# A change to a kernel

A Trainium2 kernel in raw Bass. Each change is traced through the code before it is run; then its result is given, and at the end why.

## The inputs

From the reference program:

~~~python
kernel_name = 'mk_xattn_seq_d1_seqx_r2_879c67'
_drawn_inputs = setup_inputs
def setup_inputs(seed: int=0):
    np.random.seed(seed)
    _w = jnp.asarray
    def _rec_inputs():
        import jax
        import jax.numpy as jnp
        _rk = jax.random.key(seed)
        x = 7.22e-05 + 1 * jax.random.normal(jax.random.fold_in(_rk, 1), (32, 256, 1024), jnp.float32)
        _lenS = 256 - jax.random.randint(jax.random.fold_in(_rk, 7), (32,), 0, max(1, 256 // 4) + 1, jnp.int32)
        _lenS2 = 256 - jax.random.randint(jax.random.fold_in(_rk, 8), (32,), 0, max(1, 256 // 4) + 1, jnp.int32)
        _ctx_2048P = jax.random.normal(jax.random.fold_in(_rk, 11), (32, 16, 1024), jnp.float32)
        _ctx_2048c = jax.random.dirichlet(jax.random.fold_in(_rk, 511), 0.3 * jnp.ones((16,), jnp.float32), (32, 256))
        _ctx_2048t = jnp.einsum('bsk,bkd->bsd', _ctx_2048c, _ctx_2048P)
        _ctx_2048t = _ctx_2048t * jax.lax.rsqrt(jnp.mean(jnp.square(_ctx_2048t)) + 1e-12) * 0.953939
        ctx_2048 = 4.13588e-05 + 0.999923 * (_ctx_2048t + 0.3 * jax.random.normal(jax.random.fold_in(_rk, 611), (32, 256, 1024), jnp.float32))
        return (x, ctx_2048)
    x, ctx_2048 = _rec_inputs()
    def _L0_xattn_setup():
        import jax, jax.numpy as jnp
        import numpy as np
        B, C, N = (8, 256, 1024)
        key = jax.random.key(seed)
        ks = jax.random.split(key, 7)
        s = 1.0 / np.sqrt(C)
        return {'x': jax.random.normal(ks[0], (B, C, N), dtype=jnp.float32), 'y': jax.random.normal(ks[1], (B, C, N), dtype=jnp.float32), 'w_qk': jax.random.normal(ks[2], (C, C), dtype=jnp.float32) * s, 'w_v': jax.random.normal(ks[3], (C, C), dtype=jnp.float32) * s, 'b_v': jax.random.normal(ks[4], (C,), dtype=jnp.float32) * s, 'w_t': jax.random.normal(ks[5], (C, C), dtype=jnp.float32) * s, 'b_t': jax.random.normal(ks[6], (C,), dtype=jnp.float32) * s}
    _L0_xattn_all = _L0_xattn_setup()
    _L0_xattn_in = {k: v for k, v in _L0_xattn_all.items() if k in ('w_qk', 'w_v', 'b_v', 'w_t', 'b_t')}
    del _L0_xattn_all
    return {'x': x, 'ctx_2048': ctx_2048, 'L0_xattn_w_qk': _L0_xattn_in['w_qk'], 'L0_xattn_w_v': _L0_xattn_in['w_v'], 'L0_xattn_b_v': _L0_xattn_in['b_v'], 'L0_xattn_w_t': _L0_xattn_in['w_t'], 'L0_xattn_b_t': _L0_xattn_in['b_t']}
def setup_inputs(seed=0):
    import zlib
    import numpy as np
    out = dict(_drawn_inputs(seed))
    spreads = {}
    factors = {}
    for name, (base, spread) in spreads.items():
        noise = np.random.default_rng([zlib.crc32(name.encode()), seed]).standard_normal(out[name].shape)
        drawn = base * np.exp(spread * noise) if base else spread * noise
        out[name] = jnp.asarray(drawn.astype(out[name].dtype))
    for name, factor in factors.items():
        out[name] = (out[name] * factor).astype(out[name].dtype)
    return out
~~~

## The kernel

This version passes the check below. Parts that the changes do not touch are left out, as marked.

~~~python
import concourse.bass as bass
from concourse import mybir
from concourse.alu_op_type import AluOpType as ALU
from contextlib import ExitStack
FP32 = mybir.dt.float32
FP32R = mybir.dt.float32r
ACT = mybir.ActivationFunctionType
AX = mybir.AxisListType
P = 128
Q = 32
BANK = 512
EPS = 1e-07
BIG = 3.0e38
WARM = 4
DMA = 16
Y_A11, Y_A12, Y_A22, Y_S1, Y_S2, Y_S3, Y_S4 = range(7)
B_11, B_N22, B_N21, B_T1, B_T2N, B_T4, B_T3 = range(7)
EV_S1, EV_U2, EV_U3, EV_S5 = range(4)
T_1, T_2N, T_4, T_3 = range(4)
def xattn_kernel(nc: bass.Bass, x: bass.AP, y: bass.AP, w_qk: bass.AP, w_v: bass.AP, b_v: bass.AP,
                 w_t_T: bass.AP, b_t: bass.AP, out: bass.AP):
    B, C, N = x.shape
    KT = C // P
    NT = N // P
    NP = NT // 2
    NH = N // BANK
    def by_channel(ap):
        return ap.rearrange("(k p) n -> p k n", p=P)
# ... lines 29 to 32 left out
    with ctx:
        def sb(name, shape, dt=FP32):
            return ctx.enter_context(nc.sbuf_tensor(name, shape, dt))
        def sem(name):
            return ctx.enter_context(nc.semaphore(name))
        g_hi, g_lo = sb("g_hi", [P, KT, C], FP32R), sb("g_lo", [P, KT, C], FP32R)
        hnT_hi, hnT_lo = sb("hnT_hi", [P, KT, C], FP32R), sb("hnT_lo", [P, KT, C], FP32R)
        wtT_hi, wtT_lo = sb("wtT_hi", [P, KT, C], FP32R), sb("wtT_lo", [P, KT, C], FP32R)
        bv_sb, bt_sb = sb("bv_sb", [P, KT]), sb("bt_sb", [P, KT])
        eps_wb, bias, neg_bias = sb("eps_wb", [P, KT]), sb("bias", [P, KT]), sb("neg_bias", [P, KT])
        same_row = sb("same_row", [P, P])
        zeros = sb("zeros", [P, C])
        x_sb = [sb(f"x_sb{i}", [P, KT, N]) for i in range(2)]
        x_hi = [sb(f"x_hi{i}", [P, KT, N], FP32R) for i in range(2)]
        x_lo = [sb(f"x_lo{i}", [P, KT, N], FP32R) for i in range(2)]
        y_raw = sb("y_raw", [P, 8, BANK])
        y_hi, y_lo = sb("y_hi", [P, 7, BANK], FP32R), sb("y_lo", [P, 7, BANK], FP32R)
        gx_hi, gx_lo = sb("gx_hi", [P, 7, BANK], FP32R), sb("gx_lo", [P, 7, BANK], FP32R)
        neg_b11 = sb("neg_b11", [P, BANK])
        ev = sb("ev", [P, 4, BANK])
        t_raw = ev
        z_hi, z_lo = sb("z_hi", [P, NT, C], FP32R), sb("z_lo", [P, NT, C], FP32R)
# ... lines 55 to 59 left out
        s_part, s_eps, s_inv = (sb(name, [P, N // Q]) for name in ("s_part", "s_eps", "s_inv"))
        neg_max, row_sum, row_inv = (sb(name, [P, NT]) for name in ("neg_max", "row_sum", "row_inv"))
        res = sb("res", [P, KT, N])
        wqk_sb = res[:, 0, 0:KT * C].rearrange("p (k c) -> p k c", k=KT)
        wv_sb = res[:, 0, KT * C:2 * KT * C].rearrange("p (k c) -> p k c", k=KT)
        wtT_sb = res[:, 1, 0:KT * C].rearrange("p (k c) -> p k c", k=KT)
        hnT = res[:, 1, KT * C:2 * KT * C].rearrange("p (k c) -> p k c", k=KT)
        pv = ctx.enter_context(nc.psum_tensor("pv", [P, KT, N], FP32))
        row_a = ctx.enter_context(nc.psum_tensor("row_a", [P, N], FP32))
        row_b = ctx.enter_context(nc.psum_tensor("row_b", [P, N], FP32))
        left, right = slice(0, BANK), slice(BANK, N)
        bank_a, bank_e = row_a[:, left], row_a[:, right]
        bank_c, bank_b = row_b[:, left], row_b[:, right]
        wqk_in, weights_in, y_in = sem("wqk_in"), sem("weights_in"), sem("y_in")
        x_in = [sem(f"x_in{kt}") for kt in range(KT)]
        out_stored = [sem(f"out_stored{mt}") for mt in range(KT)]
        same_row_made, zeros_made = sem("same_row_made"), sem("zeros_made")
        setup_mm, setup_dve = sem("setup_mm"), sem("setup_dve")
        g_done, z_done = sem("g_done"), sem("z_done")
        b_done, e_done, row_a_done, row_b_done = sem("b_done"), sem("e_done"), sem("row_a_done"), sem("row_b_done")
        pv_done, w_done, s_done = sem("pv_done"), sem("w_done"), sem("s_done")
        x_hi_done, y_hi_done, x_biased = sem("x_hi_done"), sem("y_hi_done"), sem("x_biased")
        neg_b11_made, gx_hi_done, t_hi_done = sem("neg_b11_made"), sem("gx_hi_done"), sem("t_hi_done")
        b_copied, e_copied = sem("b_copied"), sem("e_copied")
        exp_done, p_hi_done, z_hi_done = sem("exp_done"), sem("p_hi_done"), sem("z_hi_done")
        gx_lo_done, t_made = sem("gx_lo_done"), sem("t_made")
        max_done, inv_done = sem("max_done"), sem("inv_done")
        p_lo_done, z_lo_done, acc_done = sem("p_lo_done"), sem("z_lo_done"), sem("acc_done")
# ... lines 88 to 91 left out
        summed, t3_made, t_lo_done = sem("summed"), sem("t3_made"), sem("t_lo_done")
        block = ctx.enter_context(nc.Block())
        def run_batches(eng, first, second, middle, last):
            first(0)
            second(1)
            with eng.Fori(0, (B - 4) // 2) as i:
                middle(2 * i + 2, 0)
                middle(2 * i + 3, 1)
            middle(B - 2, 0)
            last(B - 1)
        @block.sync
        def _(sp):
            def load_x(b, par, kt):
                sp.dma_start(x_sb[par][:, kt, :], x_dram[b][:, kt, :]).then_inc(x_in[kt], DMA)
            def load_y(b):
                sp.dma_start(y_raw[:, 0, :], y_dram[b][:, 0, BANK:N]).then_inc(y_in, DMA)
                sp.dma_start(y_raw[:, 2:4, :], y_dram[b][:, 1, :].rearrange("p (h n) -> p h n", h=NH)
                             ).then_inc(y_in, DMA)
                sp.dma_start(y_raw[:, 1, :], y_dram[b][:, 0, 0:BANK]).then_inc(y_in, DMA)
            def store(b, mt):
                sp.wait_ge(out_ready, KT * b + mt + 1)
                sp.dma_start(out_dram[b][:, mt, :], res[:, mt, :]).then_inc(out_stored[mt], DMA)
            def batch(b, par, first=False, last=False):
                if not last:
                    sp.wait_ge(y_hi_done, NP * (b + 1))
                    sp.wait_ge(y_lo_done, NP * (b + 1))
                    load_y(b + 1)
                for t in range(KT):
                    if not first:
                        store(b - 1, t)
                    if not last:
                        load_x(b + 1, 1 - par, t)
# ... lines 124 to 136 left out
        def _(pool):
            def x_low(b, par, kt):
                pool.wait_ge(x_hi_done, KT * b + kt + 1)
                nc.gpsimd.tensor_tensor(x_lo[par][:, kt, :], x_sb[par][:, kt, :],
                                        x_hi[par][:, kt, :].bitcast(FP32), ALU.subtract).then_inc(x_lo_done, 1)
            def y_sums(b):
                pool.wait_ge(y_in, 3 * DMA * (b + 1))
                nc.gpsimd.tensor_tensor(y_raw[:, 4, :], y_raw[:, 0, :], y_raw[:, 3, :], ALU.add).then_inc(summed, 1)
                nc.gpsimd.tensor_tensor(y_raw[:, 6, :], y_raw[:, 0, :], y_raw[:, 1, :], ALU.add).then_inc(summed, 1)
                pool.wait_ge(summed, 4 * b + 1)
                nc.gpsimd.tensor_tensor(y_raw[:, 5, :], y_raw[:, 4, :], y_raw[:, 1, :], ALU.add).then_inc(summed, 1)
                pool.wait_ge(summed, 4 * b + 3)
                nc.gpsimd.tensor_tensor(y_raw[:, 7, :], y_raw[:, 5, :], y_raw[:, 2, :], ALU.add).then_inc(summed, 1)
            def y_low(b, t):
                cols = slice(t * P, (t + 1) * P)
                pool.wait_ge(y_hi_done, NP * b + t + 1)
                nc.gpsimd.tensor_tensor(y_lo[:, :, cols], y_raw[:, 1:8, cols], y_hi[:, :, cols].bitcast(FP32),
                                        ALU.subtract).then_inc(y_lo_done, 1)
            def t_three(b):
                pool.wait_ge(t_made, 3 * b + 2)
                nc.gpsimd.tensor_tensor(t_raw[:, T_3, :], neg_b11[:, :], t_raw[:, T_2N, :],
                                        ALU.subtract).then_inc(t3_made, 1)
            def t_low(b, h):
                pool.wait_ge(t_hi_done, 2 * b + h + 1)
                nc.gpsimd.tensor_tensor(gx_lo[:, 3 + 2 * h:5 + 2 * h, :], t_raw[:, 2 * h:2 * h + 2, :],
                                        gx_hi[:, 3 + 2 * h:5 + 2 * h, :].bitcast(FP32),
                                        ALU.subtract).then_inc(t_lo_done, 1)
            def batch(b, par, last=False):
                if not last:
                    y_sums(b + 1)
                    for t in range(NP - 1):
                        y_low(b + 1, t)
                        if t > 0:
                            x_low(b + 1, 1 - par, t - 1)
                    y_low(b + 1, NP - 1)
                    t_three(b + 1)
                    t_low(b + 1, 0)
                    t_low(b + 1, 1)
            nc.gpsimd.memset(same_row[:, :], 0.0).then_inc(same_row_made, 1)
            for q in range(P // Q):
                pool.wait_ge(same_row_made, q + 1)
                by_quadrant = same_row[:, :].rearrange("p (g i) -> p g i", i=Q)
                nc.gpsimd.affine_select(out=by_quadrant, in_=by_quadrant, compare_op=ALU.not_equal, fill=1.0,
                                        base=-Q * q, pattern=[[0, P // Q], [-1, Q]],
                                        channel_multiplier=1).then_inc(same_row_made, 1)
            x_low(0, 0, 0)
            y_sums(0)
            y_low(0, 0)
            t_three(0)
            t_low(0, 0)
            t_low(0, 1)
            for t in range(1, NP):
                y_low(0, t)
            run_batches(pool, lambda b: batch(b, 0), lambda b: batch(b, 1), batch,
                        lambda b: batch(b, 1, last=True))
        @block.scalar
        def _(act):
            def x_high(b, par, kt, early=False):
                act.wait_ge(x_in[kt], DMA * (b + 1))
                if not early:
                    act.wait_ge(w_done, KT * (b - 1))
                nc.scalar.activation(x_hi[par][:, kt, :], x_sb[par][:, kt, :], ACT.Copy).then_inc(x_hi_done, 1)
            def x_bias(b, par, kt):
                act.wait_ge(x_lo_done, KT * b + kt + 1)
                nc.scalar.activation(x_sb[par][:, kt, :], x_sb[par][:, kt, :], ACT.Identity,
                                     bias=bias[:, kt:kt + 1]).then_inc(x_biased, 1)
            def y_high(b, t, first=False):
                cols = slice(t * P, (t + 1) * P)
                act.wait_ge(summed, 4 * (b + 1))
                if not first:
                    act.wait_ge(row_b_done, NP * (b - 1) + t + 1)
                nc.scalar.activation(y_hi[:, :, cols], y_raw[:, 1:8, cols], ACT.Copy).then_inc(y_hi_done, 1)
            def gx_high(b, first=False):
                act.wait_ge(g_done, 4 * b + 1)
                if not first:
                    act.wait_ge(t3_made, b)
                nc.scalar.activation(neg_b11[:, :], row_b[:, left], ACT.Copy, scale=-1.0).then_inc(neg_b11_made, 1)
                nc.scalar.activation(gx_hi[:, B_11, :], row_b[:, left], ACT.Copy).then_inc(gx_hi_done, 1)
                act.wait_ge(g_done, 4 * b + 3)
                nc.scalar.activation(gx_hi[:, B_N22, :], row_a[:, left], ACT.Copy, scale=-1.0).then_inc(gx_hi_done, 1)
                act.wait_ge(g_done, 4 * b + 4)
                nc.scalar.activation(gx_hi[:, B_N21, :], row_a[:, right], ACT.Copy, scale=-1.0).then_inc(gx_hi_done, 1)
            def t_high(b, h):
                act.wait_ge(t_made, 3 * b + 2 + h)
                if h:
                    act.wait_ge(t3_made, b + 1)
                nc.scalar.activation(gx_hi[:, 3 + 2 * h:5 + 2 * h, :], t_raw[:, 2 * h:2 * h + 2, :],
                                     ACT.Copy).then_inc(t_hi_done, 1)
            def z_high(b, h):
                act.wait_ge(z_done, 2 * b + h + 1)
                src = (row_b, row_a)[h]
                nc.scalar.activation(z_hi[:, h * NP:(h + 1) * NP, :],
                                     src[:, :].rearrange("p (t o) -> p t o", t=NP), ACT.Copy).then_inc(z_hi_done, 1)
            def copy_b(b, t, n, to, scale):
                act.wait_ge(b_done, 3 * (NP * b + t) + n + 1)
                nc.scalar.activation(ev[:, to, :], bank_b, ACT.Copy, scale=scale).then_inc(b_copied, 1)
            def copy_e(b, t):
                act.wait_ge(e_done, NP * b + t + 1)
                nc.scalar.activation(ev[:, EV_S5, :], bank_e, ACT.Copy, scale=-1.0).then_inc(e_copied, 1)
            def exponent(b, t, r):
                j = 2 * t + r
                act.wait_ge(max_done, NT * b + j + 1)
                nc.scalar.activation(p_sb[r][:, :], p_sb[r][:, :], ACT.Exp, scale=-1.0,
                                     bias=neg_max[:, j:j + 1], accum_out=row_sum[:, j:j + 1]).then_inc(exp_done, 1)
            def p_high(b, t, r, first=False):
                j = 2 * t + r
                act.wait_ge(inv_done, NT * b + j + 1)
                if t > 0 or not first:
                    act.wait_ge(pv_done, NT * b + j - 1)
                nc.scalar.activation(p_hi[r][:, :], p_sb[r][:, :], ACT.Copy,
                                     scale=row_inv[:, j:j + 1]).then_inc(p_hi_done, 1)
            def pair(b, par, t, first=False, second=False, last=False):
                if t == 0:
                    act.wait_ge(t_lo_done, 2 * b + 1)
                copy_b(b, t, 0, EV_S1, -1.0)
                if t == 0:
                    copy_b(b, t, 1, EV_U2, -1.0)
                    act.wait_ge(t_lo_done, 2 * b + 2)
                    copy_e(b, t)
                elif t == 1:
                    copy_e(b, t)
                    copy_b(b, t, 1, EV_U2, -1.0)
                    p_high(b, t - 1, 1, first)
                else:
                    p_high(b, t - 1, 1, first)
                    copy_e(b, t)
                    copy_b(b, t, 1, EV_U2, -1.0)
                if t > 0 and not last:
                    y_high(b + 1, t - 1)
                copy_b(b, t, 2, EV_U3, 1.0)
                if t < 2:
                    x_bias(b, par, t)
                elif not last:
                    x_high(b + 1, 1 - par, t - 2, early=first)
                exponent(b, t, 0)
                exponent(b, t, 1)
                p_high(b, t, 0, first)
                if t == NP - 1:
                    p_high(b, t, 1, first)
            def batch(b, par, first=False, last=False):
                for t in range(NP):
                    pair(b, par, t, first, last=last)
                if not last:
                    y_high(b + 1, NP - 1)
                    gx_high(b + 1)
                    t_high(b + 1, 0)
                    t_high(b + 1, 1)
                    z_high(b + 1, 0)
                    z_high(b + 1, 1)
            with nc.allow_non_contiguous_dma(reason="256 biases, once"):
                act.dma_start(bv_sb[:, :], b_v.rearrange("(k p) -> p k", p=P)).then_inc(weights_in, DMA)
                act.dma_start(bt_sb[:, :], b_t.rearrange("(k p) -> p k", p=P)).then_inc(weights_in, DMA)
            for kt in range(KT):
                x_high(0, 0, kt, early=True)
            for t in range(1):
                y_high(0, t, first=True)
            gx_high(0, first=True)
            t_high(0, 0)
            t_high(0, 1)
            for t in range(1, NP):
                y_high(0, t, first=True)
            z_high(0, 0)
            z_high(0, 1)
            act.wait_ge(setup_dve, 7)
            run_batches(act, lambda b: batch(b, 0, first=True), lambda b: batch(b, 1), batch,
                        lambda b: batch(b, 1, last=True))
        @block.vector
        def _(dve):
            setup_steps = [0]
            def setup(ins):
                setup_steps[0] += 1
                ins.then_inc(setup_dve, 1)
                dve.wait_ge(setup_dve, setup_steps[0])
            def b_low(b, k, of, src, sign):
                dve.wait_ge(gx_hi_done, 3 * b + k + 1)
                hi = gx_hi[:, of, :].bitcast(FP32)
                if sign > 0:
                    nc.vector.tensor_tensor(gx_lo[:, of, :], src, hi, ALU.subtract).then_inc(gx_lo_done, 1)
                else:
                    nc.vector.scalar_tensor_tensor(out=gx_lo[:, of, :], in0=src, scalar=-1.0, in1=hi, op0=ALU.mult,
                                                   op1=ALU.subtract).then_inc(gx_lo_done, 1)
            def gx_parts(b):
                b_low(b, 0, B_11, row_b[:, left], 1)
                dve.wait_ge(neg_b11_made, b + 1)
                dve.wait_ge(g_done, 4 * b + 2)
                nc.vector.tensor_tensor(t_raw[:, T_1, :], row_b[:, right], neg_b11[:, :],
                                        ALU.add).then_inc(t_made, 1)
                dve.wait_ge(t_made, 3 * b + 1)
                dve.wait_ge(gx_hi_done, 3 * b + 2)
                nc.vector.tensor_tensor(t_raw[:, T_2N, :], t_raw[:, T_1, :], row_a[:, left],
                                        ALU.subtract).then_inc(t_made, 1)
                b_low(b, 1, B_N22, row_a[:, left], -1)
                dve.wait_ge(t_made, 3 * b + 2)
                dve.wait_ge(gx_hi_done, 3 * b + 3)
                nc.vector.scalar_tensor_tensor(out=t_raw[:, T_4, :], in0=row_a[:, right], scalar=-1.0,
                                               in1=t_raw[:, T_2N, :], op0=ALU.mult,
                                               op1=ALU.subtract).then_inc(t_made, 1)
                b_low(b, 2, B_N21, row_a[:, right], -1)
            def z_low(b, h):
                dve.wait_ge(z_hi_done, 2 * b + h + 1)
                rows = slice(h * NP, (h + 1) * NP)
                src = (row_b, row_a)[h]
                nc.vector.tensor_tensor(z_lo[:, rows, :], src[:, :].rearrange("p (t o) -> p t o", t=NP),
                                        z_hi[:, rows, :].bitcast(FP32), ALU.subtract).then_inc(z_lo_done, 1)
            def energy_out(b, t, r):
                j = 2 * t + r
                if r == 0:
                    dve.wait_ge(row_a_done, NP * b + t + 1)
                    dve.wait_ge(b_copied, 3 * (NP * b + t) + 2)
                else:
                    dve.wait_ge(row_b_done, NP * b + t + 1)
                    dve.wait_ge(b_copied, 3 * (NP * b + t) + 3)
                    dve.wait_ge(e_copied, NP * b + t + 1)
                if b > 0 or t > 0:
                    dve.wait_ge(acc_done, NT * b + j - 1)
                    dve.wait_ge(p_lo_done, NT * b + j - 1)
                nc.vector.tensor_tensor_reduce(out=p_sb[r][:, :], in0=(row_a, row_b)[r][:, :],
                                               in1=ev[:, 2 * r:2 * r + 2, :].rearrange("p k n -> p (k n)"),
                                               scale=1.0, scalar=BIG, op0=ALU.add, op1=ALU.min,
                                               accum_out=neg_max[:, j:j + 1]).then_inc(max_done, 1)
            def row_inverse(b, t, r):
                j = 2 * t + r
                dve.wait_ge(exp_done, NT * b + j + 1)
                nc.vector.reciprocal(row_inv[:, j:j + 1], row_sum[:, j:j + 1]).then_inc(inv_done, 1)
            def column_sum(b, t, r):
                j = 2 * t + r
                inv = row_inv[:, j:j + 1]
                dve.wait_ge(inv_done, NT * b + j + 1)
                if j == 0:
                    nc.vector.tensor_scalar(colsum[:, :], p_sb[r][:, :], inv, None, ALU.mult).then_inc(acc_done, 1)
                else:
                    dve.wait_ge(acc_done, NT * b + j)
                    nc.vector.scalar_tensor_tensor(out=colsum[:, :], in0=p_sb[r][:, :], scalar=inv,
                                                   in1=colsum[:, :], op0=ALU.mult,
                                                   op1=ALU.add).then_inc(acc_done, 1)
            def p_low(b, t, r):
                j = 2 * t + r
                dve.wait_ge(p_hi_done, NT * b + j + 1)
                nc.vector.scalar_tensor_tensor(out=p_lo[r][:, :], in0=p_sb[r][:, :], scalar=row_inv[:, j:j + 1],
                                               in1=p_hi[r][:, :].bitcast(FP32), op0=ALU.mult,
                                               op1=ALU.subtract).then_inc(p_lo_done, 1)
# ... lines 378 to 384 left out
            def col_inverse(b):
# ... lines 386 to 390 left out
                nc.vector.transpose(turn_buf[:, :].rearrange("p (t q) -> p t q", q=Q),
                                    s_inv[:, :].rearrange("p (t a) -> p t a", a=1)
                                    .to_broadcast([P, N // Q, Q])).then_inc(s_spread, 1)
            def scale(b, mt):
                dve.wait_ge(s_spread, b + 1)
                dve.wait_ge(pv_done, NT * (b + 1))
                nc.vector.scalar_tensor_tensor(out=pv[:, mt, :], in0=pv[:, mt, :], scalar=eps_wb[:, mt:mt + 1],
                                               in1=turn_buf[:, :], op0=ALU.add,
                                               op1=ALU.mult).then_inc(scaled, 1)
            def finish(b, mt):
                dve.wait_ge(w_done, KT * b + mt + 1)
                dve.wait_ge(x_biased, KT * b + mt + 1)
                if b > 0:
                    dve.wait_ge(out_stored[mt], DMA * b)
                nc.vector.scalar_tensor_tensor(out=res[:, mt, :], in0=pv[:, mt, :], scalar=neg_bias[:, mt:mt + 1],
                                               in1=x_sb[b % 2][:, mt, :], op0=ALU.max,
                                               op1=ALU.add).then_inc(out_ready, 1)
            def pair(b, t):
                if t == 0 and b > 0:
                    finish(b - 1, 0)
                energy_out(b, t, 0)
                energy_out(b, t, 1)
                row_inverse(b, t, 0)
                column_sum(b, t, 0)
                if t == 0 and b > 0:
                    finish(b - 1, 1)
                row_inverse(b, t, 1)
                column_sum(b, t, 1)
                p_low(b, t, 0)
                p_low(b, t, 1)
            def batch(b):
                for t in range(NP):
                    pair(b, t)
                turn(b)
                if b < B - 1:
                    gx_parts(b + 1)
                col_inverse(b)
                scale(b, 0)
                scale(b, 1)
                if b < B - 1:
                    z_low(b + 1, 0)
                    z_low(b + 1, 1)
            nc.vector.memset(zeros[:, :], 0.0).then_inc(zeros_made, 1)
            dve.wait_ge(setup_mm, 1)
            g_ps = pv[:, 0, 0:KT * C].rearrange("p (k c) -> p k c", k=KT)
            setup(nc.vector.tensor_copy(g_hi[:, :, :], g_ps))
            setup(nc.vector.tensor_tensor(g_lo[:, :, :], g_ps, g_hi[:, :, :].bitcast(FP32), ALU.subtract))
            dve.wait_ge(x_hi_done, KT)
            nc.vector.tensor_tensor(x_lo[0][:, KT - 1, :], x_sb[0][:, KT - 1, :],
                                    x_hi[0][:, KT - 1, :].bitcast(FP32), ALU.subtract).then_inc(x_lo_done, 1)
            gx_parts(0)
            dve.wait_ge(setup_mm, 2)
            h_ps = pv[:, 0, KT * C:2 * KT * C].rearrange("p (k c) -> p k c", k=KT)
            wb_ps = pv[:, 1, 0:KT]
            setup(nc.vector.tensor_scalar(hnT, h_ps, -1.0, None, ALU.mult))
            setup(nc.vector.tensor_copy(hnT_hi[:, :, :], hnT))
            setup(nc.vector.tensor_tensor(hnT_lo[:, :, :], hnT, hnT_hi[:, :, :].bitcast(FP32), ALU.subtract))
            setup(nc.vector.tensor_scalar(eps_wb[:, :], wb_ps, EPS, None, ALU.mult))
            dve.wait_ge(weights_in, 4 * DMA)
            setup(nc.vector.tensor_tensor(bias[:, :], bt_sb[:, :], wb_ps, ALU.subtract))
            setup(nc.vector.tensor_scalar(neg_bias[:, :], bias[:, :], -1.0, None, ALU.mult))
            setup(nc.vector.tensor_copy(wtT_hi[:, :, :], wtT_sb))
            setup(nc.vector.tensor_tensor(wtT_lo[:, :, :], wtT_sb, wtT_hi[:, :, :].bitcast(FP32), ALU.subtract))
            z_low(0, 0)
            z_low(0, 1)
            for b in range(B):
                batch(b)
            finish(B - 1, 0)
            finish(B - 1, 1)
        @block.tensor
        def _(pe):
            def cols_of(h):
                return slice(h * BANK, (h + 1) * BANK)
            def rows_of(tile):
                return slice(tile * P, (tile + 1) * P)
            def product(dst, t, ya, gb, start):
                for n, (a, g) in enumerate(((y_hi, gx_hi), (y_hi, gx_lo), (y_lo, gx_hi))):
                    last = nc.tensor.matmul(dst, a[:, ya, rows_of(t)], g[:, gb, :], start=start and n == 0,
                                            stop=n == 2, skip_group_check=not start)
                return last
            def p1(b, t):
                pe.wait_ge(y_lo_done, NP * b + t + 1)
                if t == 0:
                    pe.wait_ge(gx_lo_done, 3 * b + 1)
                    pe.wait_ge(z_lo_done, 2 * b + 1)
                else:
                    pe.wait_ge(max_done, NT * b + 2 * t)
                product(bank_b, t, Y_A11, B_11, True).then_inc(b_done, 1)
            def p6(b, t):
                if t == 0:
                    pe.wait_ge(t_lo_done, 2 * b + 1)
                pe.wait_ge(b_copied, 3 * (NP * b + t) + 1)
                product(bank_b, t, Y_S2, B_T2N, False).then_inc(b_done, 1)
            def p7(b, t):
                if t == 0:
                    pe.wait_ge(t_lo_done, 2 * b + 2)
                pe.wait_ge(b_copied, 3 * (NP * b + t) + 2)
                product(bank_b, t, Y_S3, B_T3, False).then_inc(b_done, 1)
            def p5(b, t):
                if t == 0:
                    pe.wait_ge(z_lo_done, 2 * b + 2)
                product(bank_e, t, Y_S1, B_T1, True).then_inc(e_done, 1)
            def p3(b, t):
                if t == 0:
                    pe.wait_ge(gx_lo_done, 3 * b + 3)
                pe.wait_ge(e_copied, NP * b + t + 1)
                return product(bank_e, t, Y_S4, B_N22, False)
            def p2(b, t):
                return product(bank_a, t, Y_A12, B_N21, True)
            def p4(b, t):
                product(bank_c, t, Y_A22, B_T4, True).then_inc(row_b_done, 1)
            def g_block(par, k):
                half, h, dst = ((0, 0, bank_c), (0, 1, bank_b), (1, 1, bank_a), (1, 0, bank_e))[k]
                for kt in range(KT):
                    for n, (g, v) in enumerate(((g_hi, x_hi), (g_lo, x_hi), (g_hi, x_lo))):
                        last = nc.tensor.matmul(dst, g[:, kt, rows_of(half)], v[par][:, kt, cols_of(h)],
                                                start=(kt == 0 and n == 0), stop=(kt == KT - 1 and n == 2))
                last.then_inc(g_done, 1)
            def z_half(par, h):
                dst = (row_b, row_a)[h]
                for i in range(NP):
                    for kt in range(KT):
                        for n, (v, w) in enumerate(((x_hi, hnT_hi), (x_hi, hnT_lo), (x_lo, hnT_hi))):
                            last = nc.tensor.matmul(dst[:, i * C:(i + 1) * C], v[par][:, kt, rows_of(h * NP + i)],
                                                    w[:, kt, :], start=(kt == 0 and n == 0),
                                                    stop=(kt == KT - 1 and n == 2))
                last.then_inc(z_done, 1)
            def w_block(par, mt, h):
                for kt in range(KT):
                    for n, (w, v) in enumerate(((wtT_hi, x_hi), (wtT_lo, x_hi), (wtT_hi, x_lo))):
# ... lines 521 to 523 left out
                return last
            def w_half(b, par, k):
                mt, h = k // NH, k % NH
                if h == 0:
                    pe.wait_ge(scaled, KT * b + mt + 1)
                last = w_block(par, mt, h)
                if h == NH - 1:
                    last.then_inc(w_done, 1)
            def pv_pass(b, t, r, n, first=False):
                j = t + NP * r
                z, p = ((z_hi, p_hi), (z_lo, p_hi), (z_hi, p_lo))[n]
                if n != 1:
                    pe.wait_ge((p_hi_done, None, p_lo_done)[n], NT * b + 2 * t + r + 1)
                for mt in range(KT):
                    if t + r + n == 0 and not first:
                        pe.wait_ge(out_ready, KT * (b - 1) + mt + 1)
                    for h in range(NH):
                        last = nc.tensor.matmul(pv[:, mt, cols_of(h)], z[:, j, rows_of(mt)], p[r][:, cols_of(h)],
                                                start=(t + r + n == 0), stop=(t == NP - 1 and r == 1 and n == 2))
                if n == 2:
                    last.then_inc(pv_done, 1)
            def add_quadrants(b):
                pe.wait_ge(s_parted, b + 1)
                nc.tensor.matmul(row_a[:, 0:N // Q], same_row[:, :], s_part[:, :],
                                 start=True, stop=True).then_inc(s_done, 1)
            def first_pair(b, par, first=False):
                p1(b, 0)
                if not first:
                    w_half(b - 1, 1 - par, 0)
                p6(b, 0)
                p5(b, 0)
                if not first:
                    w_half(b - 1, 1 - par, 1)
                p7(b, 0)
                p3(b, 0)
                p2(b, 0).then_inc(row_a_done, 1)
                p4(b, 0)
                if not first:
                    w_half(b - 1, 1 - par, 2)
                    w_half(b - 1, 1 - par, 3)
            def next_pair(b, t, first=False):
                p1(b, t)
                p5(b, t)
                p2(b, t)
                p6(b, t)
                pv_pass(b, t - 1, 0, 0, first)
                p7(b, t)
                p3(b, t).then_inc(row_a_done, 1)
                p4(b, t)
                pv_pass(b, t - 1, 0, 1)
                pv_pass(b, t - 1, 0, 2)
                for n in range(3):
                    pv_pass(b, t - 1, 1, n)
            def batch(b, par, first=False, last=False):
                first_pair(b, par, first)
                for t in range(1, NP):
                    next_pair(b, t, first)
                if not last:
                    pe.wait_ge(x_lo_done, KT * (b + 2))
                    pe.wait_ge(max_done, NT * (b + 1))
                    for k in range(4):
                        g_block(1 - par, k)
                for r in range(2):
                    for n in range(3):
                        pv_pass(b, NP - 1, r, n)
                if not last:
                    pe.wait_ge(gx_lo_done, 3 * (b + 2))
                add_quadrants(b)
                if not last:
                    z_half(1 - par, 0)
                    pe.wait_ge(s_guarded, b + 1)
                    z_half(1 - par, 1)
            pe.wait_ge(zeros_made, 1)
            for _ in range(WARM):
                nc.tensor.matmul(pv[:, 1, BANK:BANK + C], zeros[:, 0:P], zeros[:, :], start=True, stop=True)
            pe.wait_ge(wqk_in, DMA)
            for ct in range(KT):
                for kt in range(KT):
                    last = nc.tensor.matmul(pv[:, 0, ct * C:(ct + 1) * C], wqk_sb[:, kt, rows_of(ct)],
                                            wqk_sb[:, kt, :], start=(kt == 0), stop=(kt == KT - 1))
            last.then_inc(setup_mm, 1)
            pe.wait_ge(setup_dve, 2)
            pe.wait_ge(x_lo_done, KT)
            for k in range(4):
                g_block(0, k)
            pe.wait_ge(weights_in, 4 * DMA)
            for ct in range(KT):
                for kt in range(KT):
                    nc.tensor.matmul(pv[:, 0, KT * C + ct * C:KT * C + (ct + 1) * C], wv_sb[:, kt, rows_of(ct)],
                                     wtT_sb[:, kt, :], start=(kt == 0), stop=(kt == KT - 1))
            for mt in range(KT):
                for kt in range(KT):
                    last = nc.tensor.matmul(pv[:, 1, mt:mt + 1], wtT_sb[:, kt, rows_of(mt)], bv_sb[:, kt:kt + 1],
                                            start=(kt == 0), stop=(kt == KT - 1))
            last.then_inc(setup_mm, 1)
            pe.wait_ge(setup_dve, 5)
            pe.wait_ge(gx_lo_done, 3)
            z_half(0, 0)
            z_half(0, 1)
            pe.wait_ge(setup_dve, 7)
            pe.wait_ge(same_row_made, P // Q + 1)
            run_batches(pe, lambda b: batch(b, 0, first=True), lambda b: batch(b, 1), batch,
                        lambda b: batch(b, 1, last=True))
            for k in range(4):
                w_half(B - 1, 1, k)
def kernel(x, ctx_2048, L0_xattn_w_qk, L0_xattn_w_v, L0_xattn_b_v, L0_xattn_w_t, L0_xattn_b_t):
# ... lines 630 to 638 left out
    for name, value in given.items():
        a = np.ascontiguousarray(value)
        arrays[name] = a
        aps.append(nc.dram_tensor(name, a.shape, mybir.dt.from_np(a.dtype), kind="ExternalInput").ap())
    aps.append(nc.dram_tensor("out", arrays["x"].shape, FP32, kind="ExternalOutput").ap())
# ... lines 644 to 647 left out
~~~

## The check

Each version is built for the chip and then run in the instruction-level simulator with its race detector on. The run must end, and the outputs must be finite and agree with the reference within bounds. A version can fail by a data race, a semaphore race, a deadlock, NaN or inf, wrong values, a read of memory that it has not written, or a refusal by the build. The simulator fills memory that was never written with NaN and refuses most reads of bytes that still belong to an earlier tile.

## Change 1, to the kernel above

~~~diff
--- before.py
+++ after.py
@@ -12,6 +12,7 @@
 EPS = 1e-07
 BIG = 3.0e38
 WARM = 4
+KEEP = 5
 DMA = 16
 Y_A11, Y_A12, Y_A22, Y_S1, Y_S2, Y_S3, Y_S4 = range(7)
 B_11, B_N22, B_N21, B_T1, B_T2N, B_T4, B_T3 = range(7)
@@ -63,7 +64,6 @@
         wqk_sb = res[:, 0, 0:KT * C].rearrange("p (k c) -> p k c", k=KT)
         wv_sb = res[:, 0, KT * C:2 * KT * C].rearrange("p (k c) -> p k c", k=KT)
         wtT_sb = res[:, 1, 0:KT * C].rearrange("p (k c) -> p k c", k=KT)
-        hnT = res[:, 1, KT * C:2 * KT * C].rearrange("p (k c) -> p k c", k=KT)
         pv = ctx.enter_context(nc.psum_tensor("pv", [P, KT, N], FP32))
         row_a = ctx.enter_context(nc.psum_tensor("row_a", [P, N], FP32))
         row_b = ctx.enter_context(nc.psum_tensor("row_b", [P, N], FP32))
@@ -75,6 +75,7 @@
         out_stored = [sem(f"out_stored{mt}") for mt in range(KT)]
         same_row_made, zeros_made = sem("same_row_made"), sem("zeros_made")
         setup_mm, setup_dve = sem("setup_mm"), sem("setup_dve")
+        setup_y = sem("setup_y")
         g_done, z_done = sem("g_done"), sem("z_done")
         b_done, e_done, row_a_done, row_b_done = sem("b_done"), sem("e_done"), sem("row_a_done"), sem("row_b_done")
         pv_done, w_done, s_done = sem("pv_done"), sem("w_done"), sem("s_done")
@@ -180,10 +181,10 @@
                                         base=-Q * q, pattern=[[0, P // Q], [-1, Q]],
                                         channel_multiplier=1).then_inc(same_row_made, 1)
             x_low(0, 0, 0)
-            y_sums(0)
+            pool.wait_ge(y_in, 3 * DMA)
+            nc.gpsimd.tensor_tensor(y_raw[:, 6, :], y_raw[:, 0, :], y_raw[:, 1, :], ALU.add).then_inc(summed, 1)
             y_low(0, 0)
             t_three(0)
-            t_low(0, 0)
             t_low(0, 1)
             for t in range(1, NP):
                 y_low(0, t)
@@ -212,6 +213,8 @@
                     act.wait_ge(t3_made, b)
                 nc.scalar.activation(neg_b11[:, :], row_b[:, left], ACT.Copy, scale=-1.0).then_inc(neg_b11_made, 1)
                 nc.scalar.activation(gx_hi[:, B_11, :], row_b[:, left], ACT.Copy).then_inc(gx_hi_done, 1)
+                if first:
+                    y_high(0, 0, first=True)
                 act.wait_ge(g_done, 4 * b + 3)
                 nc.scalar.activation(gx_hi[:, B_N22, :], row_a[:, left], ACT.Copy, scale=-1.0).then_inc(gx_hi_done, 1)
                 act.wait_ge(g_done, 4 * b + 4)
@@ -222,11 +225,11 @@
                     act.wait_ge(t3_made, b + 1)
                 nc.scalar.activation(gx_hi[:, 3 + 2 * h:5 + 2 * h, :], t_raw[:, 2 * h:2 * h + 2, :],
                                      ACT.Copy).then_inc(t_hi_done, 1)
-            def z_high(b, h):
+            def z_high(b, h, first=False):
                 act.wait_ge(z_done, 2 * b + h + 1)
-                src = (row_b, row_a)[h]
+                src = pv[:, h, :] if first else (row_b, row_a)[h][:, :]
                 nc.scalar.activation(z_hi[:, h * NP:(h + 1) * NP, :],
-                                     src[:, :].rearrange("p (t o) -> p t o", t=NP), ACT.Copy).then_inc(z_hi_done, 1)
+                                     src.rearrange("p (t o) -> p t o", t=NP), ACT.Copy).then_inc(z_hi_done, 1)
             def copy_b(b, t, n, to, scale):
                 act.wait_ge(b_done, 3 * (NP * b + t) + n + 1)
                 nc.scalar.activation(ev[:, to, :], bank_b, ACT.Copy, scale=scale).then_inc(b_copied, 1)
@@ -253,6 +256,9 @@
                     copy_b(b, t, 1, EV_U2, -1.0)
                     act.wait_ge(t_lo_done, 2 * b + 2)
                     copy_e(b, t)
+                    if first:
+                        y_high(0, 2, first=True)
+                        z_high(0, 0, first=True)
                 elif t == 1:
                     copy_e(b, t)
                     copy_b(b, t, 1, EV_U2, -1.0)
@@ -264,12 +270,17 @@
                 if t > 0 and not last:
                     y_high(b + 1, t - 1)
                 copy_b(b, t, 2, EV_U3, 1.0)
+                if t == 0 and first:
+                    y_high(0, 3, first=True)
+                    act.wait_ge(setup_dve, 7)
                 if t < 2:
                     x_bias(b, par, t)
                 elif not last:
                     x_high(b + 1, 1 - par, t - 2, early=first)
                 exponent(b, t, 0)
                 exponent(b, t, 1)
+                if t == 0 and first:
+                    z_high(0, 1, first=True)
                 p_high(b, t, 0, first)
                 if t == NP - 1:
                     p_high(b, t, 1, first)
@@ -288,16 +299,10 @@
                 act.dma_start(bt_sb[:, :], b_t.rearrange("(k p) -> p k", p=P)).then_inc(weights_in, DMA)
             for kt in range(KT):
                 x_high(0, 0, kt, early=True)
-            for t in range(1):
-                y_high(0, t, first=True)
             gx_high(0, first=True)
             t_high(0, 0)
+            y_high(0, 1, first=True)
             t_high(0, 1)
-            for t in range(1, NP):
-                y_high(0, t, first=True)
-            z_high(0, 0)
-            z_high(0, 1)
-            act.wait_ge(setup_dve, 7)
             run_batches(act, lambda b: batch(b, 0, first=True), lambda b: batch(b, 1), batch,
                         lambda b: batch(b, 1, last=True))
         @block.vector
@@ -335,8 +340,8 @@
             def z_low(b, h):
                 dve.wait_ge(z_hi_done, 2 * b + h + 1)
                 rows = slice(h * NP, (h + 1) * NP)
-                src = (row_b, row_a)[h]
-                nc.vector.tensor_tensor(z_lo[:, rows, :], src[:, :].rearrange("p (t o) -> p t o", t=NP),
+                src = (row_b, row_a)[h][:, :] if b > 0 else pv[:, h, :]
+                nc.vector.tensor_tensor(z_lo[:, rows, :], src.rearrange("p (t o) -> p t o", t=NP),
                                         z_hi[:, rows, :].bitcast(FP32), ALU.subtract).then_inc(z_lo_done, 1)
             def energy_out(b, t, r):
                 j = 2 * t + r
@@ -410,8 +415,16 @@
                     finish(b - 1, 0)
                 energy_out(b, t, 0)
                 energy_out(b, t, 1)
+                if t == 0 and b == 0:
+                    z_low(0, 0)
+                if t == 1 and b == 0:
+                    setup(nc.vector.tensor_copy(wtT_hi[:, :, :], wtT_sb))
+                    setup(nc.vector.tensor_tensor(wtT_lo[:, :, :], wtT_sb, wtT_hi[:, :, :].bitcast(FP32),
+                                                  ALU.subtract))
                 row_inverse(b, t, 0)
                 column_sum(b, t, 0)
+                if t == 0 and b == 0:
+                    z_low(0, 1)
                 if t == 0 and b > 0:
                     finish(b - 1, 1)
                 row_inverse(b, t, 1)
@@ -438,21 +451,26 @@
             dve.wait_ge(x_hi_done, KT)
             nc.vector.tensor_tensor(x_lo[0][:, KT - 1, :], x_sb[0][:, KT - 1, :],
                                     x_hi[0][:, KT - 1, :].bitcast(FP32), ALU.subtract).then_inc(x_lo_done, 1)
+            dve.wait_ge(y_in, 3 * DMA)
+            nc.vector.tensor_tensor(y_raw[:, 4, :], y_raw[:, 0, :], y_raw[:, 3, :], ALU.add).then_inc(setup_y, 1)
+            dve.wait_ge(setup_y, 1)
+            nc.vector.tensor_tensor(y_raw[:, 5, :], y_raw[:, 4, :], y_raw[:, 1, :], ALU.add).then_inc(setup_y, 1)
+            dve.wait_ge(setup_y, 2)
+            nc.vector.tensor_tensor(y_raw[:, 7, :], y_raw[:, 5, :], y_raw[:, 2, :], ALU.add).then_inc(summed, 3)
             gx_parts(0)
+            dve.wait_ge(t_hi_done, 1)
+            nc.vector.tensor_tensor(gx_lo[:, 3:5, :], t_raw[:, 0:2, :], gx_hi[:, 3:5, :].bitcast(FP32),
+                                    ALU.subtract).then_inc(t_lo_done, 1)
             dve.wait_ge(setup_mm, 2)
             h_ps = pv[:, 0, KT * C:2 * KT * C].rearrange("p (k c) -> p k c", k=KT)
             wb_ps = pv[:, 1, 0:KT]
-            setup(nc.vector.tensor_scalar(hnT, h_ps, -1.0, None, ALU.mult))
-            setup(nc.vector.tensor_copy(hnT_hi[:, :, :], hnT))
-            setup(nc.vector.tensor_tensor(hnT_lo[:, :, :], hnT, hnT_hi[:, :, :].bitcast(FP32), ALU.subtract))
-            setup(nc.vector.tensor_scalar(eps_wb[:, :], wb_ps, EPS, None, ALU.mult))
+            setup(nc.vector.tensor_scalar(hnT_hi[:, :, :], h_ps, -1.0, None, ALU.mult))
+            setup(nc.vector.scalar_tensor_tensor(out=hnT_lo[:, :, :], in0=h_ps, scalar=-1.0,
+                                                 in1=hnT_hi[:, :, :].bitcast(FP32), op0=ALU.mult, op1=ALU.subtract))
             dve.wait_ge(weights_in, 4 * DMA)
             setup(nc.vector.tensor_tensor(bias[:, :], bt_sb[:, :], wb_ps, ALU.subtract))
             setup(nc.vector.tensor_scalar(neg_bias[:, :], bias[:, :], -1.0, None, ALU.mult))
-            setup(nc.vector.tensor_copy(wtT_hi[:, :, :], wtT_sb))
-            setup(nc.vector.tensor_tensor(wtT_lo[:, :, :], wtT_sb, wtT_hi[:, :, :].bitcast(FP32), ALU.subtract))
-            z_low(0, 0)
-            z_low(0, 1)
+            setup(nc.vector.tensor_scalar(eps_wb[:, :], wb_ps, EPS, None, ALU.mult))
             for b in range(B):
                 batch(b)
             finish(B - 1, 0)
@@ -468,11 +486,12 @@
                     last = nc.tensor.matmul(dst, a[:, ya, rows_of(t)], g[:, gb, :], start=start and n == 0,
                                             stop=n == 2, skip_group_check=not start)
                 return last
-            def p1(b, t):
+            def p1(b, t, first=False):
                 pe.wait_ge(y_lo_done, NP * b + t + 1)
                 if t == 0:
-                    pe.wait_ge(gx_lo_done, 3 * b + 1)
-                    pe.wait_ge(z_lo_done, 2 * b + 1)
+                    pe.wait_ge(gx_lo_done, 3 * b + (3 if first else 1))
+                    if not first:
+                        pe.wait_ge(z_lo_done, 2 * b + 1)
                 else:
                     pe.wait_ge(max_done, NT * b + 2 * t)
                 product(bank_b, t, Y_A11, B_11, True).then_inc(b_done, 1)
@@ -486,8 +505,10 @@
                     pe.wait_ge(t_lo_done, 2 * b + 2)
                 pe.wait_ge(b_copied, 3 * (NP * b + t) + 2)
                 product(bank_b, t, Y_S3, B_T3, False).then_inc(b_done, 1)
-            def p5(b, t):
-                if t == 0:
+            def p5(b, t, first=False):
+                if t == 0 and first:
+                    pe.wait_ge(t_lo_done, 1)
+                elif t == 0:
                     pe.wait_ge(z_lo_done, 2 * b + 2)
                 product(bank_e, t, Y_S1, B_T1, True).then_inc(e_done, 1)
             def p3(b, t):
@@ -499,15 +520,16 @@
                 return product(bank_a, t, Y_A12, B_N21, True)
             def p4(b, t):
                 product(bank_c, t, Y_A22, B_T4, True).then_inc(row_b_done, 1)
+            g_blocks = ((0, 0, bank_c), (0, 1, bank_b), (1, 1, bank_a), (1, 0, bank_e))
             def g_block(par, k):
-                half, h, dst = ((0, 0, bank_c), (0, 1, bank_b), (1, 1, bank_a), (1, 0, bank_e))[k]
+                half, h, dst = g_blocks[k]
                 for kt in range(KT):
                     for n, (g, v) in enumerate(((g_hi, x_hi), (g_lo, x_hi), (g_hi, x_lo))):
                         last = nc.tensor.matmul(dst, g[:, kt, rows_of(half)], v[par][:, kt, cols_of(h)],
                                                 start=(kt == 0 and n == 0), stop=(kt == KT - 1 and n == 2))
                 last.then_inc(g_done, 1)
-            def z_half(par, h):
-                dst = (row_b, row_a)[h]
+            def z_half(par, h, first=False):
+                dst = pv[:, h, :] if first else (row_b, row_a)[h][:, :]
                 for i in range(NP):
                     for kt in range(KT):
                         for n, (v, w) in enumerate(((x_hi, hnT_hi), (x_hi, hnT_lo), (x_lo, hnT_hi))):
@@ -535,7 +557,9 @@
                 if n != 1:
                     pe.wait_ge((p_hi_done, None, p_lo_done)[n], NT * b + 2 * t + r + 1)
                 for mt in range(KT):
-                    if t + r + n == 0 and not first:
+                    if t + r + n == 0 and first:
+                        pe.wait_ge(z_lo_done, mt + 1)
+                    elif t + r + n == 0:
                         pe.wait_ge(out_ready, KT * (b - 1) + mt + 1)
                     for h in range(NH):
                         last = nc.tensor.matmul(pv[:, mt, cols_of(h)], z[:, j, rows_of(mt)], p[r][:, cols_of(h)],
@@ -546,21 +570,30 @@
                 pe.wait_ge(s_parted, b + 1)
                 nc.tensor.matmul(row_a[:, 0:N // Q], same_row[:, :], s_part[:, :],
                                  start=True, stop=True).then_inc(s_done, 1)
-            def first_pair(b, par, first=False):
+            def very_first_pair():
+                p1(0, 0, first=True)
+                p2(0, 0)
+                p5(0, 0, first=True)
+                p6(0, 0)
+                pe.wait_ge(setup_dve, 4)
+                z_half(0, 0, first=True)
+                p7(0, 0)
+                p3(0, 0).then_inc(row_a_done, 1)
+                p4(0, 0)
+                pe.wait_ge(setup_dve, 7)
+                z_half(0, 1, first=True)
+            def first_pair(b, par):
                 p1(b, 0)
-                if not first:
-                    w_half(b - 1, 1 - par, 0)
+                w_half(b - 1, 1 - par, 0)
                 p6(b, 0)
                 p5(b, 0)
-                if not first:
-                    w_half(b - 1, 1 - par, 1)
+                w_half(b - 1, 1 - par, 1)
                 p7(b, 0)
                 p3(b, 0)
                 p2(b, 0).then_inc(row_a_done, 1)
                 p4(b, 0)
-                if not first:
-                    w_half(b - 1, 1 - par, 2)
-                    w_half(b - 1, 1 - par, 3)
+                w_half(b - 1, 1 - par, 2)
+                w_half(b - 1, 1 - par, 3)
             def next_pair(b, t, first=False):
                 p1(b, t)
                 p5(b, t)
@@ -575,7 +608,10 @@
                 for n in range(3):
                     pv_pass(b, t - 1, 1, n)
             def batch(b, par, first=False, last=False):
-                first_pair(b, par, first)
+                if first:
+                    very_first_pair()
+                else:
+                    first_pair(b, par)
                 for t in range(1, NP):
                     next_pair(b, t, first)
                 if not last:
@@ -602,10 +638,21 @@
                     last = nc.tensor.matmul(pv[:, 0, ct * C:(ct + 1) * C], wqk_sb[:, kt, rows_of(ct)],
                                             wqk_sb[:, kt, :], start=(kt == 0), stop=(kt == KT - 1))
             last.then_inc(setup_mm, 1)
+            for _ in range(KEEP):
+                nc.tensor.matmul(pv[:, 1, BANK:BANK + C], zeros[:, 0:P], zeros[:, :], start=True, stop=True)
             pe.wait_ge(setup_dve, 2)
+            for kt in range(KT):
+                pe.wait_ge(x_hi_done, kt + 1)
+                for half, h, dst in g_blocks:
+                    for n, g in enumerate((g_hi, g_lo)):
+                        nc.tensor.matmul(dst, g[:, kt, rows_of(half)], x_hi[0][:, kt, cols_of(h)],
+                                         start=(kt == 0 and n == 0), stop=False)
             pe.wait_ge(x_lo_done, KT)
-            for k in range(4):
-                g_block(0, k)
+            for half, h, dst in g_blocks:
+                for kt in range(KT):
+                    last = nc.tensor.matmul(dst, g_hi[:, kt, rows_of(half)], x_lo[0][:, kt, cols_of(h)],
+                                            start=False, stop=(kt == KT - 1))
+                last.then_inc(g_done, 1)
             pe.wait_ge(weights_in, 4 * DMA)
             for ct in range(KT):
                 for kt in range(KT):
@@ -616,11 +663,6 @@
                     last = nc.tensor.matmul(pv[:, 1, mt:mt + 1], wtT_sb[:, kt, rows_of(mt)], bv_sb[:, kt:kt + 1],
                                             start=(kt == 0), stop=(kt == KT - 1))
             last.then_inc(setup_mm, 1)
-            pe.wait_ge(setup_dve, 5)
-            pe.wait_ge(gx_lo_done, 3)
-            z_half(0, 0)
-            z_half(0, 1)
-            pe.wait_ge(setup_dve, 7)
             pe.wait_ge(same_row_made, P // Q + 1)
             run_batches(pe, lambda b: batch(b, 0, first=True), lambda b: batch(b, 1), batch,
                         lambda b: batch(b, 1, last=True))
~~~

### Trace

1. The hunks in order.
   - `KEEP = 5`: constant for extra matmuls on `pv` bank 3.
   - `hnT` removed from `res[:, 1, 512:1024]`.
   - `setup_y`: new semaphore.
   - Pool start: batch 0 keeps only the slot 6 sum, one `summed` increment. `t_low(0, 0)` is gone and `t_low(0, 1)` stays.
   - ACT `gx_high`: `y_high(0, 0)` is moved inside it.
   - ACT `z_high`: batch 0 reads `pv[:, h, :]`.
   - ACT `pair`: takes `y_high(0, 2)`, `y_high(0, 3)`, both `z_high` calls and the `setup_dve` 7 wait.
   - DVE: `z_low` reads `pv` for b = 0; the `wtT` split moves to pair 1; sums 4, 5, 7 are added with `summed` +3; the h = 0 low half of T goes to `gx_lo[:, 3:5]` with `t_lo_done` +1; the setup steps are reordered.
   - PE: `p1` and `p5` get first variants, `z_half` can write `pv`, `pv_pass` waits on `z_lo_done`, and `very_first_pair` is new. G accumulates in four banks in two phases, and the setup waits before the batches are dropped.

2. Sizes: KT=2, NT=8, NP=4, NH=2, B=32. Is the `setup_dve` numbering right? The order is now g_hi 1, g_lo 2, hnT_hi 3, hnT_lo 4, bias 5, neg_bias 6, eps_wb 7, wtT_hi 8, wtT_lo 9. PE waits 4 before `z_half(0, 0)`, which needs both hnT parts and bank 1 free of `h_ps` reads. It waits 7 before `z_half(0, 1)`, which overwrites the bank of `wb_ps`, last read by step 7. ACT waits 7 before `x_bias`, and bias is step 5. The first `w_half` waits `scaled` >= 1, which DVE increments after its own wait for step 9. All closed.

3. Does `res` get overwritten early? `wtT_sb` is read by DVE in pair 1 of batch 0, and `finish(0, 1)` writes `res[:, 1, :]` only in batch 1 on the same engine, after the wait for step 9. No printed line still reads `hnT`. Closed.

4. `summed`: Pool adds 1 and DVE adds 3, and ACT's first wait is `4 * (b + 1)` = 4, which only both together can reach. Pool's later wait for 5 follows `y_low(0, 0)`, whose `y_hi_done` came after 4. DVE separates its three sums with `setup_y` waits 1 and 2. The next `load_y` waits `y_hi_done` >= 4, so DVE's reads are over. An increment of 3 on a compute instruction is unusual: the Trainium skill's quick reference speaks of compute semaphores stepping by 1, which does not by itself show a refusal here.

5. G in two phases: for kt = 0 and 1, each of bank_c, bank_b, bank_a, bank_e receives hi and lo products, with `start` only at the first product of each bank. Then `g_hi` with `x_lo` is added and `g_done` goes 1 to 4 in the old bank order. The Trainium skill's PSUM page says `first_mm` clears bits of a whole 2 KiB bank; the four open groups lie in four banks, so none clears another. KEEP writes bank 3 of `pv` while DVE reads bank 0. Values stay right.

6. `p1(0, 0, first=True)` drops the z wait and asks for `gx_lo_done` >= 3. The third `b_low` follows every DVE read of the four row banks, and its waits on `gx_hi_done` and `neg_b11_made` cover ACT's reads. bank_b, bank_a and bank_e are free to rewrite.

7. z in `pv`: `z_half(0, 0)` writes banks 0 and 1, whose last DVE reads were steps 1 to 4. `z_high` reads after `z_done`, `z_low` after `z_hi_done`, so those two never overlap on a bank. The first `pv_pass` waits `z_lo_done` >= mt + 1 before writing `pv[:, mt]`, which covers both readers. Closed.

8. Is there a cycle? ACT runs copy_b 0 (b_done 1), copy_b 1 (b_done 2), `t_lo_done` 2, copy_e (e_done 1), `y_high(0, 2)`, `z_high(0, 0)` (z_done 1), copy_b 2 (b_done 3). PE runs p1, p2, p5, p6 (b_copied 1), z_half 0, p7 (b_copied 2), p3 (e_copied 1), p4, z_half 1. DVE then gets row_a_done 1, b_copied 3 and row_b_done 1, and frees the exponents. `z_low(0, 1)` needs `z_high(0, 1)`, which needs `max_done` 2 (already given) and `z_done` 2. `p_low(0, 0, 1)` needs ACT's p_high in pair 1, which needs b_done 5; p1(0, 1) waits `max_done` >= 2 and p6(0, 1) waits b_copied >= 4, both met. Every wait has a supplier.

9. `x_lo_done` has two suppliers in batch 0, Pool for kt 0 and DVE for kt 1. `x_bias(0, 0, 0)` waits only >= 1. PE waited for 2 before G's second phase, and ACT's copy_b waited on `b_done` after that, so both are known complete. The loss of the old z wait does no harm here.

10. `t_lo_done` now also has two suppliers. DVE: `dve.wait_ge(t_hi_done, 1)`, then subtracts into `gx_lo[:, 3:5, :]` reading `t_raw[:, 0:2, :]`, +1. Pool: `t_low(0, 1)` waits `t_hi_done` >= 2, then writes `gx_lo[:, 5:7, :]`, +1. Does anything put DVE's increment first? ACT's `t_high(0, 1)` waits `t_made` >= 3 and `t3_made` >= 1. DVE gives `t_made` 3 at T_4, before `b_low(b, 2, ...)` and before its low-half subtract. Pool gives `t3_made` itself. No wait of ACT or Pool on this path follows DVE's subtract, so Pool's increment may come first.

11. Who waits for only 1? PE in p5: `pe.wait_ge(t_lo_done, 1)`, then reads `gx_lo[:, 3]` (B_T1). p6 waits for 1 and reads slot 4. ACT in pair 0 waits for 1, then copy_b writes `ev[:, 0, :]`, the same bytes as `t_raw[:, T_1, :]` that DVE reads. Before the change both increments were Pool's, h = 0 first, so the value 1 meant h = 0.

12. Could another wait rescue those readers? p1's `gx_lo_done` >= 3 is incremented by the DVE instruction just before the subtract. `y_lo_done` >= 1 comes from Pool, before t_three. `b_done` >= 1 inherits only these and PE's earlier waits, none of which covers the subtract. PE's `setup_dve` 4 would cover the subtract, but it stands after p5 and p6. No rescue. The likely timing has DVE ahead (it starts after T_4 and one short subtract, while Pool waits for a further ACT pass), so values may well be right, yet the wait for 1 can be met by either engine's increment.

13. Later batches: both `t_low` calls are again on Pool, and their waits of 2b + 1 follow the total of 2 from batch 0, so the ambiguity is in batch 0 only.

14. Weighing: deadlock, bank conflicts, stale `res` bytes and PSUM flags close. The left-out lines (`col_inverse`, `turn`, part of `w_block`) do not bear on this. The remaining fault is `t_lo_done` >= 1 with unordered DVE and Pool increments. Its consequence would be a data race on `gx_lo` slots 3 and 4 and on `ev` slots 0 and 1, but the ambiguous wait is met before those accesses. The forecast is a semaphore race report; a detector that follows only the order that happened would let it through.

Verdict before the run: it fails with a semaphore race (chance of passing: 24 in 100).

### Result

The version failed with a semaphore race.

~~~text
SemaphoreRace: Pool (I-222) increments semaphore 150:t_lo_done from 1 to 2 and is not ordered after Activation (I-438)'s wait for it >= 1, which can be met by DVE (I-1302) (incremented it to 1) and also by this update: on hardware the wait may pass after either.
~~~

## Trying a fix

Steps 10 and 11 found this: DVE I-1302 raised t_lo_done to 1, Activation I-438 waited for 1, and Pool I-222 raised it to 2 unordered. Pool must increment after DVE, so one Pool wait before `t_low(0, 1)` covers ACT, p5 and p6 together.

~~~diff
--- before.py
+++ after.py
@@ -186,4 +186,5 @@
             y_low(0, 0)
             t_three(0)
+            pool.wait_ge(t_lo_done, 1)
             t_low(0, 1)
             for t in range(1, NP):
~~~

Pool's increment now follows the DVE increment that the waits for 1 count, so only DVE can meet them. Totals stay the same. No cycle forms: DVE's subtract needs `t_hi_done` 1, which needs nothing that Pool gives after `t_three(0)`. `summed` is split over two engines too, but no wait asks for less than 4. Left-out lines or another fault hidden behind this report remain the main risk. Chance of passing: 87 in 100.

The patched version passed the check.

The run confirms that this one ordering removes the race and that the check finds no second fault behind it; the patched version was not run on a chip. The patch cures the fault and keeps the split of the work. It gives up the overlap of Pool's `t_low(0, 1)` with DVE's low-half subtract. A semaphore of its own for DVE's half, with the waits in ACT, `p5`, `p6` and `p7` changed, would be another place.

## Why change 1 failed

The rule behind the message, for increments of 1 and a wait that is not already met by increments that the waiting engine knows complete: an increment that a wait for at least a count did not count must be ordered after that wait, or after the increments that the wait counted. Pool's increment in batch 0 was ordered after neither. Before the change both increments were Pool's, in program order with `t_low(0, 0)` first, so the lower count always meant the first half.

By the code a chip is exposed too: with Pool first, PE may read `gx_lo` slots 3 and 4 unwritten, and ACT may overwrite `ev` slot 0 while DVE reads it (not run).

The trace in hindsight. Steps 10 to 12 decided it, and they hold. The result settles the doubt of steps 12 and 14: DVE did come first in the run, and the checker still reported the race, so it does not follow only the order that occurred. The increment of 3 on `summed` in step 4 was a doubt; the build and simulator accept it, since the patched version keeps it and passes, which settles nothing about the chip.

To carry over. When one of several increments of 1 on a semaphore moves to another engine, check every wait for less than the total that the waiting engine does not already know to be met: each increment that the wait is not meant to count must be ordered after the wait or after the increments that it counts, or the wait no longer says which piece is ready.
